# A change to a kernel

A Trainium2 kernel in raw Bass. Each change is traced through the code before it is run; then its result is given, and at the end why.

## The inputs

From the reference program:

~~~python
kernel_name = 'mk_decoder_postln_d1_seqx_r4_4de6a4'
~~~

The reference program's inputs, by name, type and shape:

~~~text
x: float32 [4, 512, 512]
itok_BxS_13_99985: int32 [4, 512]
ctx_2048: float32 [4, 512, 512]
L0_attn_Wq: float32 [512, 512]
L0_attn_Wk: float32 [512, 512]
L0_attn_Wv: float32 [512, 512]
L0_attn_Wo: float32 [512, 512]
L0_attn_Wg1: float32 [512, 32]
L0_attn_Wg2: float32 [32, 512]
L0_attn_norm_weight: float32 [512]
L0_ffn_gate_weight: float32 [128, 512]
L0_ffn_gate_up_proj: float32 [48, 384, 512]
L0_ffn_down_proj: float32 [48, 512, 192]
L0_ffn_old_to_new: int32 [128]
~~~

## The kernel

This version passes the check below. Parts that the changes do not touch are left out, as marked.

~~~python
from contextlib import ExitStack
import numpy as np
import concourse.bass as bass
from concourse import mybir
F32 = mybir.dt.float32
BF16 = mybir.dt.bfloat16
F16 = mybir.dt.float16
I32 = mybir.dt.int32
U32 = mybir.dt.uint32
ALU = mybir.AluOpType
ACT = mybir.ActivationFunctionType
AX = mybir.AxisListType
P = 128
D = 512
KC = D // P
NB, SEQ = 4, 512
CH = SEQ // P
TOK = NB * SEQ
NT = TOK // P
H, HD = 16, 32
# ... lines 21 to 27 left out
SLOT_T = NT + E1 - 1
SLOTS = SLOT_T * P
OLD, E2, TOPK = 128, 48, 8
FI = 192
CAP = 192
HALF = CAP // 2
NA, NBB = 12, 16
GE = 8
NG = E2 // GE
ROW = D + E2
SPARE = 2 * P
# ... lines 39 to 41 left out
def shape_constants():
# ... lines 43 to 58 left out
    c = {
# ... lines 60 to 62 left out
        "ids": (i[:, None] + P * np.arange(NT)[None, :]),
        "tile_no": np.broadcast_to(np.arange(SLOT_T), (P, SLOT_T)),
        "n_iota": np.broadcast_to(np.arange(E2), (P, E2)),
        "ab_iota": np.broadcast_to(np.concatenate([np.arange(NA), np.arange(NBB)]), (P, NA + NBB)),
        "place_no": (NBB * (np.arange(GE * NA)[:, None] % NA) + np.arange(NBB)[None, :]),
# ... lines 68 to 74 stand in the diff
        def sb(name, shape, dt=F32):
            return ctx.enter_context(nc.sbuf_tensor(name, shape, dt))
        def sem(name):
            return ctx.enter_context(nc.semaphore(name))
        def sem2(name):
            return [sem(name + "_even"), sem(name + "_odd")]
        arena = sb("arena", [P, ARENA])
        cut = [0]
        def take(name, shape, dt=F32):
            words = int(np.prod(shape[1:])) * mybir.dt.size(dt) // 4
            at, cut[0] = cut[0], cut[0] + (words + 7) // 8 * 8
            assert cut[0] <= ARENA, (name, cut[0])
            part = arena[0:shape[0], at:at + words]
            if dt != F32:
                part = part.bitcast(dt)
            axes = "abcd"[:len(shape) - 1]
            if len(axes) == 1:
                return part
            return part.rearrange(f"p ({' '.join(axes)}) -> p {' '.join(axes)}", **dict(zip(axes[1:], shape[2:])))
        x1_d = nc.dram_tensor("x1_rows", (TOK + SPARE, D), F32, kind="Internal").ap()
        x2_d = nc.dram_tensor("x2_rows", (TOK + SPARE, ROW), F32, kind="Internal").ap()
        y_d = nc.dram_tensor("y_rows", (TOK + SPARE, D), F32, kind="Internal").ap()
        token_of_slot_d = nc.dram_tensor("token_of_slot", (SLOTS, 1), I32, kind="Internal").ap()
        token_of_place_d = nc.dram_tensor("token_of_place", (E2 * CAP, 1), I32, kind="Internal").ap()
        eye = sb("eye", [P, P])
# ... lines 100 to 105 left out
        before = sb("before", [P, P])
# ... lines 107 to 117 left out
        ctxw = sb("ctxw", [P, E1, KC, D])
# ... lines 119 to 156 left out
        rank = sb("rank", [P, E1, NT])
        lot = sb("lot", [P, E1, NT])
        tiles = sb("tiles", [P, E1])
# ... lines 160 to 170 stand in the diff
        x1gT = sb("x1gT", [P, 2, KC, P])
        sig_s = sb("sig_s", [P, D])
        s_act = sb("s_act", [P, D])
        h1 = sb("h1", [P, D])
        h1T = sb("h1T", [P, KC, P])
        r2 = sb("r2", [P, D])
        stat2 = sb("stat2", [P, 6]); mv2 = sb("mv2", [P, 2]); ve2 = sb("ve2", [P, 1]); rstd2 = sb("rstd2", [P, 1])
        x2o = sb("x2o", [P, 2, ROW])
        x2T = sb("x2T", [P, KC, P])
# ... lines 180 to 183 left out
        logits = sb("logits", [P, E2])
        top8 = sb("top8", [P, TOPK])
        marked = sb("marked", [P, E2])
        neg_max = sb("neg_max", [P, 1])
        es = sb("es", [P, E2]); es1 = sb("es1", [P, E2]); es_inv = sb("es_inv", [P, E2])
# ... lines 189 to 207 left out
        hot_a = take("hot_a", [P, 2, NT, GE, NA], F16)
        hot_b = take("hot_b", [P, NT, GE, NBB], F16)
        hot_id = take("hot_id", [P, 2, NT, GE, NBB], F16)
        tab = take("tab", [GE * NA, GE, NBB])
        tab_r = take("tab_r", [GE * NA, NBB])
        tab_spare = take("tab_spare", [GE * NA, NBB])
# ... lines 214 to 219 stand in the diff
        xgT = take("xgT", [P, 2, KC, CAP])
        w_col = take("w_col", [HALF, 2, 2])
        sig_a = take("sig_a", [P, CAP]); sig_c = take("sig_c", [P, CAP])
        g_a = take("g_a", [P, CAP]); g_c = take("g_c", [P, CAP])
        h_a = take("h_a", [P, 2, CAP])
        h_c = take("h_c", [P, 2, CAP])
        ye = take("ye", [HALF, 2, 2, D])
# ... lines 227 to 231 left out
        ps = ctx.enter_context(nc.psum_tensor("ps", [P, 8, 512], F32))
        PQ, PK, PV, PT, PS0, PO, PM = 0, 1, 2, 3, 4, 6, 7
        consts_in = sem("consts_in"); gate_in = sem("gate_in"); ctx_in = sem("ctx_in"); wqkv_in = sem("wqkv_in")
        xT_in = [sem(f"xT_in{c}") for c in range(CH)]
        x_in = [sem(f"x_in{c}") for c in range(CH)]
        setup = sem("setup"); zeroed = sem("zeroed"); sort_v = sem("sort_v"); sort_p = sem("sort_p")
        slot_sorted = sem("slot_sorted"); slots_cleared = sem("slots_cleared"); slots_named = sem("slots_named")
        rows_cleared = sem("rows_cleared")
        v_made = sem("v_made"); q_made = sem("q_made"); k_made = sem("k_made")
        v_copied = sem("v_copied"); q_sig = sem("q_sig"); k_sig = sem("k_sig")
        q_silu = sem("q_silu"); k_silu = sem("k_silu")
        q_r1 = sem("q_r1"); k_r1 = sem("k_r1"); q_r2 = sem("q_r2"); k_r2 = sem("k_r2")
        q_rotated = sem("q_rotated"); k_rotated = sem("k_rotated"); k_decayed = sem("k_decayed")
        q_turned = sem("q_turned"); k_turned = sem("k_turned")
        qT_copied = sem("qT_copied"); qT_decayed = sem("qT_decayed"); kT_copied = sem("kT_copied")
        g1_made = sem("g1_made"); g1_copied = sem("g1_copied"); gate_made = sem("gate_made"); gate_sig = sem("gate_sig")
        scored = sem("scored"); masked = sem("masked")
        add_made = sem("add_made"); add_cut = sem("add_cut"); st_decayed = sem("st_decayed"); st_new = sem("st_new")
        o_made = sem("o_made"); o_gated = sem("o_gated"); squared = sem("squared"); ms_made = sem("ms_made")
        ms_plus = sem("ms_plus"); rms_made = sem("rms_made"); o_normed = sem("o_normed")
# ... lines 252 to 258 stand in the diff
        ve2_made = sem("ve2_made"); rstd2_made = sem("rstd2_made"); x2_made = sem("x2_made")
        x2_turned = sem("x2_turned"); x2T_copied = sem("x2T_copied"); lg_made = sem("lg_made")
        router_v = sem("router_v"); rstep = sem("weights_v"); w_inverted = sem("w_inverted"); es_made = sem("es_made"); routed = sem("routed"); x2_kept = sem2("x2_kept")
        pick_v = sem("pick_v"); pick_p = sem("pick_p")
        wnat_in = sem("wnat_in"); tab_v = sem("tab_v"); pos_made = sem("pos_made"); hot_made = sem("hot_made")
# ... lines 264 to 270 stand in the diff
        yf_in = sem2("yf_in"); r3_made = sem("r3_made"); stat3_made = sem("stat3_made"); mv3_made = sem("mv3_made")
        ve3_made = sem("ve3_made"); rstd3_made = sem("rstd3_made"); out_made = sem2("out_made"); out_kept = sem2("out_kept")
        CONSTS = [(eye, "eye"), (decay, "decay"), (dq, "dq"), (dk, "dk"), (lam, "lam"), (cos, "cos"), (sin, "sin"),
                  (block_diag, "block"), (before, "before"), (ids, "ids"), (tile_no, "tile_no"),
                  (n_iota, "n_iota"), (ab_iota, "ab_iota"), (diag8, "diag8"), (place_no, "place_no"), (spare_i, "spare"), (wg1, "wg1"), (wg2, "wg2"),
                  (nw, "nw"), (tok_i, "tok"), (wo, "wo")]
        CONSTS_IN = 16 * len(CONSTS)
        def whole(t):
            return t[(slice(None),) * len(t.shape)]
        def batches(eng, step):
            with eng.Fori(0, NB - 1) as b:
                step(b, False)
            step(NB - 1, True)
        def at_least(eng, s, n):
            if not (isinstance(n, int) and n <= 0):
# ... lines 286 to 305 stand in the diff
            for c in range(CH):
                sp.dma_start(xT[:, c], d["xT"][c]).then_inc(xT_in[c], 16)
                if c == 0:
                    for n in (2, 0, 1):
                        sp.dma_start(wqkv[:, :, n, :], d["wqkv"][:, :, n, :]).then_inc(wqkv_in, 16)
                    for t, name in CONSTS:
                        sp.dma_start(whole(t), d[name]).then_inc(consts_in, 16)
# ... lines 313 to 316 left out
            sp.dma_start(whole(ctxw), d["ctxw"]).then_inc(ctx_in, 16)
            sp.wait_ge(zeroed, 2)
            sp.wait_ge(consts_in, CONSTS_IN)
            for r in range(TOK, TOK + SPARE, P):
                sp.dma_start(x1_d[r:r + P, :], zero[:, :]).then_inc(rows_cleared, 16)
                sp.dma_start(x2_d[r:r + P, 0:D], zero[:, :]).then_inc(rows_cleared, 16)
                sp.dma_start(x2_d[r:r + P, D:ROW], zero[:, 0:E2]).then_inc(rows_cleared, 16)
                sp.dma_start(y_d[r:r + P, :], zero[:, :]).then_inc(rows_cleared, 16)
            sp.dma_start(token_of_slot_d.rearrange("(p j) a -> p (j a)", p=P), spare_i[:, :]).then_inc(slots_cleared, 16)
            for t in range(NT):
                sp.dma_start(y_d[t * P:(t + 1) * P, :], zero[:, :]).then_inc(y_cleared, 16)
            def a_batch(b, last):
                for c in range(CH):
                    t = 4 * b + c
                    if not last:
                        sp.wait_ge(g1_made, t + 1)
                        sp.dma_start(xT[:, c], d["xT"][bass.ds(t + CH, 1)].rearrange("a p k t -> (a p) k t")).then_inc(xT_in[c], 16)
                    for cc in ([c - 1] if c else []) + ([c] if c == CH - 1 else []):
                        tt = 4 * b + cc
                        sp.wait_ge(x1_made, tt + 1)
                        sp.dma_start(x1_d[bass.ds(P * tt, P), :], x1o[:, cc % 2, :]).then_inc(x1_kept[cc % 2], 16)
# ... lines 338 to 373 stand in the diff
                for p in range(2):
                    t = 2 * i + p
                    sp.wait_ge(out_made[p], i)
                    sp.dma_start(yf[p], y_d[bass.ds(P * t, P), :]).then_inc(yf_in[p], 16)
                    sp.dma_start(xf[p], x2_d[bass.ds(P * t, P), 0:D]).then_inc(yf_in[p], 16)
        @block.tensor
        def _(pe):
# ... lines 381 to 414 left out
            def main(b, c, last):
# ... lines 416 to 453 left out
                first = True
                if c:
                    pe.wait_ge(st_new, 3 * b + c)
                    for g in range(G):
                        pe.matmul(ps[:, PO, g * P:(g + 1) * P], q_decT[:, g, :], state[:, (c - 1) % 2, g, :],
                                  start=first, stop=False, skip_group_check=True)
                        first = False
                for h in range(H):
                    m = pe.matmul(ps[:, PO, h * HD:(h + 1) * HD], weighted[:, h, :], v[:, c % 2, h * HD:(h + 1) * HD],
                                  start=first, stop=(h == H - 1), skip_group_check=True)
                    first = False
# ... lines 465 to 485 left out
            pe.wait_ge(sort_v, 5)
# ... lines 487 to 490 left out
            BT, BS, BH, BY, BX, BL = 0, 1, 3, 4, 6, 7
            def expert_of(j):
                return pe.value_load(eid_i[0:1, bass.ds(j, 1)], min_val=0, max_val=E1 - 1)
            def turn_x(p, k):
                pe.wait_ge(x1_got[p], 16 * (k + 1))
                at_least(pe, xg1_copied, 2 * k + p)
                for q in range(KC):
                    m = pe.transpose(ps[:, BT, q * P:(q + 1) * P], x1g[:, p, q * P:(q + 1) * P], eye[:, :])
                m.then_inc(xg1_turned, 1)
            def up(j, p, k):
                e = expert_of(j)
                pe.wait_ge(xg1_copied, 2 * k + p + 1)
                at_least(pe, h1_made[p], k)
                for q in range(KC):
# ... lines 505 to 526 stand in the diff
                    m = pe.transpose(ps[:, BX, q * P:(q + 1) * P], x2o[:, p, q * P:(q + 1) * P], eye[:, :])
                m.then_inc(x2_turned, 1)
                pe.wait_ge(x2T_copied, 2 * k + p + 1)
                at_least(pe, routed, 2 * k + p)
# ... lines 531 to 543 stand in the diff
                js = slice(half * NT // 2, (half + 1) * NT // 2)
                out = ps[:, half, 0:NT // 2 * E2]
                pe.matmul(out, before_b[:, :], sel[:, js, :].rearrange("p j n -> p (j n)"), start=True, stop=False)
                pe.matmul(out, ones_b[:, :], sel_before[:, js, :].rearrange("p j n -> p (j n)"),
                          start=False, stop=True).then_inc(pos_made, 1)
            for g in range(NG):
# ... lines 550 to 556 left out
            def c_turn(p, k):
                pe.wait_ge(got[p], 32 * (k + 1))
# ... lines 559 to 564 left out
            def c_up(p, k):
                pe.wait_ge(gu_in[p], 16 * (k + 1))
# ... lines 567 to 573 left out
            def c_down(p, k):
                pe.wait_ge(dn_in[p], 32 * (k + 1))
                pe.wait_ge(h_made, 2 * (2 * k + p + 1))
                at_least(pe, y_scaled[1 - p], 2 * (k + p))
                for h in range(2):
                    cols = slice(h * HALF, (h + 1) * HALF)
                    pe.matmul(ps[0:HALF, CY + h, :], h_a[:, p, cols], wdn[p][:, 0, :], start=True, stop=False)
# ... lines 581 to 587 stand in the diff
                if not last:
# ... lines 589 to 595 stand in the diff
            def copy_v(b, c):
                t = 4 * b + c
                act.wait_ge(v_made, t + 1)
                if not (isinstance(t, int) and t < 2):
                    act.wait_ge(o_made, t - 1)
                act.activation(v[:, c % 2, :], ps[:, PV, :], ACT.Copy).then_inc(v_copied, 1)
            def sigmoids(b, c, which):
# ... lines 603 to 606 left out
                act.activation(buf[:, :], ps[:, bank, :], ACT.Sigmoid).then_inc(done, 1)
            def main(b, c, last):
                t = 4 * b + c
                act.wait_ge(q_turned, t + 1)
                for j in range(HG):
                    rows = slice(j * HD, (j + 1) * HD)
# ... lines 613 to 615 left out
                act.activation(g1T[:, :], ps[0:RANK, PM, 0:P], ACT.Copy).then_inc(g1_copied, 1)
# ... lines 617 to 622 left out
                act.activation(whole(kT), ps[:, PT, :].rearrange("p (g t) -> p g t", g=G), ACT.Copy).then_inc(kT_copied, 1)
# ... lines 624 to 634 left out
            def a_batch(b, last):
                for c in range(CH):
                    main(b, c, last)
            batches(act, a_batch)
            BT, BS, BH, BX = 0, 1, 3, 6
            def front(p, k):
                act.wait_ge(xg1_turned, 2 * k + p + 1)
                act.activation(x1gT[:, p].rearrange("p k t -> p (k t)"), ps[:, BT, :], ACT.Copy).then_inc(xg1_copied, 1)
# ... lines 643 to 659 stand in the diff
                act.dma_start(wgu[p], d["gu"][bass.ds(n, 1)].rearrange("a p k o -> (a p) k o")).then_inc(gu_in[p], 16)
            def load_down(n, p, k):
                at_least(act, dn_made[p], k)
                act.dma_start(wdn[p][:, 0, :], d["dn"][bass.ds(n, 1), 0:P, :].rearrange("a p h -> (a p) h")).then_inc(dn_in[p], 16)
                act.dma_start(wdn[p][P // 2:P, 1, :], d["dn"][bass.ds(n, 1), P:FI, :].rearrange("a p h -> (a p) h")).then_inc(dn_in[p], 16)
            def copy_x(p, k):
                act.wait_ge(c_turned[p], k + 1)
                act.activation(xgT[:, p, 0:2, :], ps[:, CT, 0:2 * CAP].rearrange("p (q s) -> p q s", q=2), ACT.Copy)\
                   .then_inc(c_copied, 1)
            def scale_y(p, k):
                act.wait_ge(dn_made[p], k + 1)
                act.wait_ge(w_copied[p], k + 1)
# ... lines 672 to 678 stand in the diff
                act.activation(sig_c[0:P // 2, :], ps[0:P // 2, CG + 1, 0:CAP], ACT.Sigmoid).then_inc(c_sig, 1)
                if left == 2:
                    load_up(n + 2, p, k + 1)
                if not first:
                    scale_y(1 - p, k - (1 - p))
                if not last:
                    load_down(n + 1, 1 - p, k + p)
                if not last:
                    copy_x(1 - p, k + p)
            act.wait_ge(o_made, NT)
            load_up(0, 0, 0)
# ... lines 690 to 696 stand in the diff
                    act.wait_ge(out_made[p], i + 1)
                    act.dma_start(d["out"][bass.ds(P * (2 * i + p), P), :], out_t[p]).then_inc(out_kept[p], 16)
# ... lines 699 to 701 left out
        def _(dve):
# ... lines 703 to 705 left out
            dve.tensor_copy(tok_f[:, :], tok_i[:, :]).then_inc(sort_v, 1)
            dve.wait_ge(sort_v, 1)
            for e in range(E1 - 1):
                m = dve.tensor_scalar(ge[:, e, :], tok_f[:, :], float(PER * (e + 1)), None, ALU.is_ge)
            m.then_inc(sort_v, 1)
            dve.wait_ge(sort_v, 2)
            dve.tensor_scalar(onehot[:, 0, :], ge[:, 0, :], -1.0, 1.0, ALU.mult, ALU.add)
            dve.tensor_tensor(onehot[:, 1:E1 - 1, :], ge[:, 0:E1 - 2, :], ge[:, 1:E1 - 1, :], ALU.subtract)
            dve.tensor_copy(onehot[:, E1 - 1, :], ge[:, E1 - 2, :]).then_inc(sort_v, 1)
# ... lines 715 to 729 left out
            dve.tensor_tensor(whole(rank), whole(rank), whole(cum), ALU.add).then_inc(sort_v, 1)
            dve.wait_ge(sort_v, 8)
            dve.tensor_reduce(tiles[:, :], whole(lot), AX.X, ALU.add).then_inc(sort_v, 1)
            dve.tensor_tensor(whole(rank), whole(rank), whole(total), ALU.subtract).then_inc(sort_v, 1)
            dve.wait_ge(sort_v, 10)
            dve.tensor_tensor_scan(tiles_cum[:, :], ones[:, 0:E1], tiles[:, :], 0.0, ALU.mult, ALU.add).then_inc(sort_v, 1)
            dve.wait_ge(sort_v, 11)
            dve.tensor_tensor(start[:, :], tiles_cum[:, :], tiles[:, :], ALU.subtract).then_inc(sort_v, 1)
            dve.tensor_scalar(eid_f[:, :], tile_no[:, :], tiles_cum[:, 0:1], None, ALU.is_ge).then_inc(sort_v, 1)
            dve.wait_ge(sort_v, 13)
            dve.tensor_scalar(start[:, :], start[:, :], float(P), None, ALU.mult).then_inc(sort_v, 1)
            for e in range(1, E1 - 1):
                dve.wait_ge(sort_v, 13 + (e > 1))
                dve.scalar_tensor_tensor(eid_f[:, :], tile_no[:, :], tiles_cum[:, e:e + 1], eid_f[:, :], ALU.is_ge, ALU.add)\
                   .then_inc(sort_v, 1)
                dve.wait_ge(sort_v, 14 + e)
            dve.tensor_copy(eid_i[:, :], eid_f[:, :]).then_inc(slot_sorted, 1)
            for e in range(E1):
                m = dve.scalar_tensor_tensor(rank[:, e, :], rank[:, e, :], start[:, e:e + 1], onehot[:, e, :], ALU.add, ALU.mult)
            m.then_inc(sort_v, 1)
# ... lines 750 to 756 stand in the diff
            dve.tensor_scalar(kept_bias[:, :], ps[:, PS0, KC * E2:(KC + 1) * E2], -1.0, -NEG, ALU.add, ALU.mult).then_inc(pick_v, 1)
            def silu(b, c, which):
# ... lines 759 to 841 left out
            def a_batch(b, last):
                for c in range(CH):
                    main(b, c, last)
            batches(dve, a_batch)
            BS, BY, BL = 1, 4, 7
            def hidden(p, k):
                dve.wait_ge(s_sig, 2 * k + p + 1)
                at_least(dve, h1_made[1 - p], k + p)
                dve.tensor_tensor(s_act[:, :], ps[:, BS + p, :], sig_s[:, :], ALU.mult).then_inc(s_silu, 1)
# ... lines 851 to 870 stand in the diff
                dve.wait_ge(router_v, v0 + 1)
                settle(dve)
                dve.max(top8[:, :], logits[:, :]).then_inc(router_v, 1)
                dve.wait_ge(router_v, v0 + 2)
                settle(dve)
                dve.match_replace(marked[:, :], top8[:, :], logits[:, :], TAKEN).then_inc(router_v, 1)
                dve.tensor_scalar(neg_max[:, :], top8[:, 0:1], -1.0, None, ALU.mult).then_inc(router_v, 1)
                dve.wait_ge(router_v, v0 + 4)
                dve.tensor_scalar(not_chosen[:, :], marked[:, :], TAKEN / 2, -1.0, ALU.is_le, ALU.add).then_inc(rstep, 1)
                dve.wait_ge(es_made, 2 * k + p + 1)
                r0 = 5 * j
                dve.tensor_scalar(es1[:, :], es[:, :], -1.0, 1.0, ALU.mult, ALU.add).then_inc(rstep, 1)
                dve.wait_ge(rstep, r0 + 2)
                dve.reciprocal(es_inv[:, :], es1[:, :]).then_inc(rstep, 1)
                dve.wait_ge(rstep, r0 + 3)
                dve.tensor_tensor(expo[:, :], es[:, :], es_inv[:, :], ALU.mult).then_inc(rstep, 1)
                dve.wait_ge(rstep, r0 + 4)
                dve.scalar_tensor_tensor(chosen[:, :], marked[:, :], TAKEN / 2, expo[:, :], ALU.is_le, ALU.mult,
                                         accum_out=w_sum[:, :]).then_inc(rstep, 1)
                dve.wait_ge(rstep, r0 + 5)
                dve.reciprocal(w_inv[:, :], w_sum[:, :]).then_inc(w_inverted, 1)
# ... lines 892 to 899 stand in the diff
                dve.tensor_tensor(whole(tab), ps[0:GE * NA, 2 + g % 2, 0:GE * NBB].rearrange("r (n b) -> r n b", n=GE),
                                  diag8[:, :].unsqueeze(2).to_broadcast([GE * NA, GE, NBB]), ALU.mult).then_inc(tab_masked, 1)
                dve.wait_ge(tab_masked, g + 1)
                at_least(dve, tab_cut, g)
                dve.tensor_reduce(tab_r[:, :], whole(tab).rearrange("r n b -> r b n"), AX.X, ALU.add).then_inc(tab_summed, 1)
# ... lines 905 to 907 left out
                dve.scalar_tensor_tensor(tab_i[:, g, :], tab_r[:, :], float(TOK), tab_spare[:, :], ALU.add, ALU.add).then_inc(tab_cut, 1)
# ... lines 909 to 915 left out
            dve.tensor_scalar(whole(sel), whole(wnat), 0.0, None, ALU.is_ge).then_inc(tab_v, 1)
# ... lines 917 to 937 left out
            for g in range(NG):
# ... lines 939 to 948 left out
                dve.tensor_tensor(hot_id[:, g % 2].rearrange("p j n b -> p j (n b)"), whole(hot_b).rearrange("p j n b -> p j (n b)"),
                                  ids_h[:, :].unsqueeze(2).to_broadcast([P, NT, GE * NBB]), ALU.mult).then_inc(hot_made, 1)
# ... lines 951 to 955 left out
            def copy_x(n, p, k):
                dve.wait_ge(c_turned[p], k + 1)
                dve.tensor_copy(xgT[:, p, 2:4, :], ps[:, CT + 1, 0:2 * CAP].rearrange("p (q s) -> p q s", q=2))\
                   .then_inc(c_copied, 1)
                at_least(dve, y_scaled[p], 2 * k)
                dve.tensor_copy(w_col[:, p, :], xg[:, p, :, bass.ds(n + D, 1)].rearrange("p h a -> p (h a)")).then_inc(w_copied[p], 1)
            def scale_y(p, k):
                dve.wait_ge(dn_made[p], k + 1)
                dve.wait_ge(w_copied[p], k + 1)
# ... lines 965 to 971 stand in the diff
                dve.tensor_tensor(g_c[HI, :], ps[LO, CG + 1, 0:CAP], sig_c[LO, :], ALU.mult).then_inc(g_made, 1)
                dve.wait_ge(g_made, 2 * (2 * k + p) + 1)
                at_least(dve, dn_made[p], k)
                dve.tensor_tensor(h_a[:, p, :], ps[:, CG, CAP:2 * CAP], g_a[:, :], ALU.mult).then_inc(h_made, 1)
                dve.wait_ge(g_made, 2 * (2 * k + p) + 2)
                dve.tensor_tensor(h_c[HI, p, :], ps[HI, CG + 1, 0:CAP], g_c[HI, :], ALU.mult).then_inc(h_made, 1)
                if not first:
                    scale_y(1 - p, k - (1 - p))
# ... lines 980 to 986 stand in the diff
                    t = 2 * i + p
                    dve.wait_ge(yf_in[p], 32 * (i + 1))
                    dve.tensor_tensor(r3[p], yf[p], xf[p], ALU.add).then_inc(r3_made, 1)
                    dve.wait_ge(r3_made, t + 1)
                    dve.bn_stats(stat3[:, :], r3[p]).then_inc(stat3_made, 1)
                    dve.wait_ge(stat3_made, t + 1)
                    settle(dve)
                    dve.bn_aggr(mv3[:, :], stat3[:, :]).then_inc(mv3_made, 1)
                    dve.wait_ge(rstd3_made, t + 1)
                    dve.wait_ge(out_kept[p], 16 * i)
                    dve.tensor_scalar(out_t[p], r3[p], mv3[:, 0:1], rstd3[:, 0:1], ALU.subtract, ALU.mult).then_inc(out_made[p], 1)
        @block.gpsimd
        def _(pool):
            pool.memset(minus_half[:, :], -0.5).then_inc(setup, 1)
            pool.memset(whole(q_blocks), 0.0).then_inc(zeroed, 1)
# ... lines 1002 to 1027 left out
            def main(b, c, last):
# ... lines 1029 to 1043 left out
                pool.tensor_scalar(ms_eps[:, :], ms[:, :], 1.0 / HD, RMS_EPS, ALU.mult, ALU.add).then_inc(ms_plus, 1)
                pool.wait_ge(ms_plus, t + 1)
                at_least(pool, o_normed, t)
                pool.tensor_tensor(rms_inv[:, :], ms_eps[:, :], minus_half[:, :], ALU.pow).then_inc(rms_made, 1)
                if c == CH - 1:
                    if not last:
# ... lines 1050 to 1056 stand in the diff
                                        in_=ids_i[:, j:j + 1], in_offset=None).then_inc(slots_named, 16)
            pool.wait_ge(setup, 2)
            rotate(0, 0, 0)
            rotate(0, 0, 1)
            def a_batch(b, last):
# ... lines 1062 to 1121 stand in the diff
                pool.tensor_scalar(ve3[:, :], mv3[:, 1:2], 1.0, LN_EPS, ALU.mult, ALU.add).then_inc(ve3_made, 1)
                pool.wait_ge(ve3_made, t + 1)
                pool.tensor_tensor(rstd3[:, :], ve3[:, :], minus_half[:, 0:1], ALU.pow).then_inc(rstd3_made, 1)
def kernel(**inputs):
# ... lines 1126 to 1129 left out
    def rows(w):
# ... lines 1131 to 1156 left out
~~~

## The check

Each version is built for the chip and then run in the instruction-level simulator with its race detector on. The run must end, and the outputs must be finite and agree with the reference within bounds. A version can fail by a data race, a semaphore race, a deadlock, NaN or inf, wrong values, a read of memory that it has not written, or a refusal by the build. The simulator fills memory that was never written with NaN and refuses most reads of bytes that still belong to an earlier tile.

## Change 1, to the kernel above

~~~diff
--- before.py
+++ after.py
@@ -68,7 +68,7 @@
         "diag8": (np.arange(GE * NA)[:, None] // NA == np.arange(GE)[None, :]),
     }
     c = {k: np.ascontiguousarray(v, dtype=f) for k, v in c.items()}
-    c["spare"] = (TOK + np.arange(SLOTS) % SPARE).astype(np.int32).reshape(P, SLOT_T)
+    c["spare"] = (TOK + i[:, None] + P * (np.arange(SLOT_T)[None, :] % 2)).astype(np.int32)
     return c
 def build(nc, d):
     with ExitStack() as ctx:
@@ -160,11 +160,14 @@
         tiles_cum = sb("tiles_cum", [P, E1])
         start = sb("start", [P, E1])
         dest = sb("dest", [P, NT])
+        slot_i = sb("slot_i", [P, NT], I32)
+        row_i = sb("row_i", [P, NT], I32)
         dest_i = sb("dest_i", [P, NT], U32)
         ids_i = sb("ids_i", [P, NT], I32)
         spare_i = sb("spare_i", [P, SLOT_T], I32)
         eid_f = sb("eid_f", [P, SLOT_T])
         eid_i = sb("eid_i", [P, SLOT_T], I32)
+        slot_token = sb("slot_token", [P, SLOT_T], I32)
         idx_g = sb("idx_g", [P, 2], I32)
         idx_s = sb("idx_s", [P, 2], I32)
         x1g = sb("x1g", [P, 2, D])
@@ -214,6 +217,7 @@
         tab_i = take("tab_i", [GE * NA, NG, NBB], I32)
         wgu = [wqkv[:, k, :, :].rearrange("p a b -> p (a b)").rearrange("p (k o) -> p k o", k=KC) for k in range(2)]
         wdn = [wqkv[:, 2 + k, 0:2, :] for k in range(2)]
+        place_token = take("place_token", [HALF, E2, 2], I32)
         cidx_g = take("cidx_g", [HALF, 2, 2], I32)
         cidx_s = take("cidx_s", [HALF, 2, 2], I32)
         xg = take("xg", [HALF, 2, 2, ROW])
@@ -252,7 +256,7 @@
         o_turned = sem("o_turned"); oT_copied = sem("oT_copied"); wo_made = sem("wo_made")
         r1_made = sem("r1_made"); stat1_made = sem("stat1_made"); mv1_made = sem("mv1_made")
         ve1_made = sem("ve1_made"); rstd1_made = sem("rstd1_made"); x1_made = sem("x1_made"); x1_kept = sem2("x1_kept")
-        idx_g_in = sem2("idx_g_in"); idx_s_in = sem2("idx_s_in"); x1_got = sem2("x1_got")
+        slot_token_in = sem("slot_token_in"); idx_g_set = sem("idx_g_set"); idx_s_set = sem("idx_s_set"); x1_got = sem2("x1_got")
         xg1_turned = sem("xg1_turned"); xg1_copied = sem("xg1_copied"); s_made = sem("s_made"); s_sig = sem("s_sig")
         s_silu = sem("s_silu"); h1_made = sem2("h1_made"); h1_turned = sem("h1_turned"); h1_copied = sem("h1_copied")
         y1_made = sem("y1_made"); r2_made = sem2("r2_made"); stat2_made = sem("stat2_made"); mv2_made = sem("mv2_made")
@@ -264,7 +268,7 @@
         tab_made = sem("tab_made"); tab_cut = sem("tab_cut"); places_kept = sem("places_kept")
         c_half = sem("c_half"); tstep = sem("place_v"); hot_b_made = sem("hot_b_made")
         tab_masked = sem("tab_masked"); tab_summed = sem("tab_summed"); tab_spared = sem("tab_spared"); passed = sem("passed")
-        gu_in = sem2("gu_in"); dn_in = sem2("dn_in"); cg_in = sem2("cg_in"); cs_in = sem2("cs_in")
+        gu_in = sem2("gu_in"); dn_in = sem2("dn_in"); place_token_in = sem("place_token_in"); cg_set = sem("cg_set"); cs_set = sem("cs_set")
         got = sem2("got"); c_turned = sem2("c_turned"); c_copied = sem("c_copied"); w_copied = sem2("w_copied")
         gu_made = sem2("gu_made"); c_sig = sem("c_sig"); g_made = sem("g_made"); h_made = sem("h_made")
         dn_made = sem2("dn_made"); y_scaled = sem2("y_scaled"); y_added = sem2("y_added"); y_cleared = sem("y_cleared")
@@ -286,20 +290,22 @@
                 eng.wait_ge(s, n)
         def settle(eng):
             eng.sem_inc(passed, 1)
+        def is_first(n):
+            return isinstance(n, int) and n == 0
         def tails_before(b, c):
             return 4 * b + (c if c == 0 else c - 1)
-        def slot_tiles(eng, step):
-            with eng.Fori(0, SLOT_T // 2) as i:
-                step(2 * i, 0, i, i)
-                step(2 * i + 1, 1, i, i + 1)
-            step(SLOT_T - 1, 0, SLOT_T // 2, None)
-        def experts(eng, step):
+        def units(eng, count, step):
+            pairs = (count - 3) // 2
             step(0, 0, 0, 2)
-            with eng.Fori(0, (E2 - 4) // 2) as i:
+            with eng.Fori(0, pairs) as i:
                 step(2 * i + 1, 1, i, 2)
                 step(2 * i + 2, 0, i + 1, 2)
-            for n in range(E2 - 3, E2):
-                step(n, n % 2, n // 2, min(E2 - 1 - n, 2))
+            for n in range(2 * pairs + 1, count):
+                step(n, n % 2, n // 2, min(count - 1 - n, 2))
+        def before_it(p, k):
+            return 1 - p, k - (1 - p)
+        def after_it(p, k):
+            return 1 - p, k + p
         block = ctx.enter_context(nc.Block())
         @block.sync
         def _(sp):
@@ -338,36 +344,18 @@
                         if not last:
                             sp.dma_start(x_res[:, cc, :], d["x"][bass.ds(P * (tt + CH), P), :]).then_inc(x_in[cc], 16)
             batches(sp, a_batch)
-            def slot_idx(j, p, k):
-                at_least(sp, x1_got[p], 16 * k)
-                src = token_of_slot_d[bass.ds(P * j, P), :]
-                sp.dma_start(idx_g[:, p:p + 1], src).then_inc(idx_g_in[p], 16)
-                at_least(sp, x2_kept[p], 16 * k)
-                sp.dma_start(idx_s[:, p:p + 1], src).then_inc(idx_s_in[p], 16)
             sp.wait_ge(slots_named, 16 * NT)
-            with sp.Fori(0, SLOT_T // 2) as i:
-                slot_idx(2 * i, 0, i)
-                slot_idx(2 * i + 1, 1, i)
-            slot_idx(SLOT_T - 1, 0, SLOT_T // 2)
+            sp.dma_start(slot_token[:, :], token_of_slot_d.rearrange("(p j) a -> p (j a)", p=P)).then_inc(slot_token_in, 16)
             sp.wait_ge(x2_kept[0], 16 * (SLOT_T - SLOT_T // 2))
             sp.wait_ge(x2_kept[1], 16 * (SLOT_T // 2))
             sp.dma_start(whole(wnat), x2_d[0:TOK, D:ROW].rearrange("(j p) n -> p j n", p=P)).then_inc(wnat_in, 16)
             for g in range(NG):
+                rows = slice(g * GE * CAP, (g + 1) * GE * CAP)
                 sp.wait_ge(tab_cut, g + 1)
-                sp.dma_start(token_of_place_d[g * GE * CAP:(g + 1) * GE * CAP, :].rearrange("(r b) a -> r (b a)", b=NBB),
-                             tab_i[:, g, :]).then_inc(places_kept, 16)
-            sp.wait_ge(places_kept, 16 * NG)
-            def expert_idx(n, p, k):
-                src = token_of_place_d[bass.ds(CAP * n, CAP), :].rearrange("(p h) a -> p (h a)", h=2)
-                at_least(sp, got[p], 32 * k)
-                sp.dma_start(cidx_g[:, p, :], src).then_inc(cg_in[p], 16)
-                at_least(sp, y_added[p], 32 * k)
-                sp.dma_start(cidx_s[:, p, :], src).then_inc(cs_in[p], 16)
-            expert_idx(0, 0, 0)
-            expert_idx(1, 1, 0)
-            with sp.Fori(1, E2 // 2) as i:
-                expert_idx(2 * i, 0, i)
-                expert_idx(2 * i + 1, 1, i)
+                sp.dma_start(token_of_place_d[rows, :].rearrange("(r b) a -> r (b a)", b=NBB), tab_i[:, g, :]).then_inc(places_kept, 16)
+                sp.wait_ge(places_kept, 16 * (g + 1))
+                sp.dma_start(place_token[:, g * GE:(g + 1) * GE, :],
+                             token_of_place_d[rows, :].rearrange("(n p h) a -> p n (h a)", n=GE, h=2)).then_inc(place_token_in, 16)
             for p in range(2):
                 sp.wait_ge(y_added[p], 32 * (E2 // 2))
             with sp.Fori(0, NT // 2) as i:
@@ -505,22 +493,7 @@
                     m = pe.matmul(ps[:, BS + p, :], x1gT[:, p, q, :], ctxw[:, bass.ds(e, 1), q, :].rearrange("p a n -> p (a n)"),
                                   start=(q == 0), stop=(q == KC - 1))
                 m.then_inc(s_made, 1)
-            def b_tile(j, p, k, next_k):
-                e = expert_of(j)
-                pe.wait_ge(h1_made[p], k + 1)
-                for q in range(KC):
-                    m = pe.transpose(ps[:, BH, q * P:(q + 1) * P], h1[:, q * P:(q + 1) * P], eye[:, :])
-                m.then_inc(h1_turned, 1)
-                if next_k is not None:
-                    turn_x(1 - p, next_k)
-                pe.wait_ge(h1_copied, 2 * k + p + 1)
-                at_least(pe, r2_made[p], k)
-                for q in range(KC):
-                    m = pe.matmul(ps[:, BY + p, :], h1T[:, q, :], ctxw[:, bass.ds(e, 1), q, :].rearrange("p a n -> p (a n)"),
-                                  start=(q == 0), stop=(q == KC - 1))
-                m.then_inc(y1_made, 1)
-                if next_k is not None:
-                    up(j + 1, 1 - p, next_k)
+            def route(p, k):
                 pe.wait_ge(x2_made, 2 * k + p + 1)
                 at_least(pe, x2T_copied, 2 * k + p)
                 for q in range(KC):
@@ -531,13 +504,32 @@
                 for q in range(KC):
                     m = pe.matmul(ps[:, BL, 0:E2], x2T[:, q, :], router[:, q, :], start=(q == 0), stop=(q == KC - 1))
                 m.then_inc(lg_made, 1)
+            def b_tile(j, p, k, left):
+                if not is_first(j):
+                    route(*before_it(p, k))
+                e = expert_of(j)
+                pe.wait_ge(h1_made[p], k + 1)
+                for q in range(KC):
+                    m = pe.transpose(ps[:, BH, q * P:(q + 1) * P], h1[:, q * P:(q + 1) * P], eye[:, :])
+                m.then_inc(h1_turned, 1)
+                if left:
+                    turn_x(*after_it(p, k))
+                pe.wait_ge(h1_copied, 2 * k + p + 1)
+                at_least(pe, r2_made[p], k)
+                for q in range(KC):
+                    m = pe.matmul(ps[:, BY + p, :], h1T[:, q, :], ctxw[:, bass.ds(e, 1), q, :].rearrange("p a n -> p (a n)"),
+                                  start=(q == 0), stop=(q == KC - 1))
+                m.then_inc(y1_made, 1)
+                if left:
+                    up(j + 1, *after_it(p, k))
             pe.wait_ge(r1_made, NT)
             pe.wait_ge(o_gated, NT)
             pe.wait_ge(slot_sorted, 1)
             pe.wait_ge(ctx_in, 16)
             turn_x(0, 0)
             up(0, 0, 0)
-            slot_tiles(pe, b_tile)
+            units(pe, SLOT_T, b_tile)
+            route((SLOT_T - 1) % 2, (SLOT_T - 1) // 2)
             pe.wait_ge(tab_v, 17)
             pe.wait_ge(c_half, 2)
             for half in range(2):
@@ -581,7 +573,7 @@
                     m = pe.matmul(ps[0:HALF, CY + h, :], h_c[P - FI + P:P, p, cols], wdn[p][P - FI + P:P, 1, :], start=False, stop=True)
                 m.then_inc(dn_made[p], 1)
             def c_expert(n, p, k, left):
-                first, last = isinstance(n, int) and n == 0, left == 0
+                first, last = is_first(n), left == 0
                 c_up(p, k)
                 if not first:
                     c_down(1 - p, k - (1 - p))
@@ -589,7 +581,7 @@
                     c_turn(1 - p, k + p)
             pe.wait_ge(tab_cut, NG)
             c_turn(0, 0)
-            experts(pe, c_expert)
+            units(pe, E2, c_expert)
             c_down(1, E2 // 2 - 1)
         @block.scalar
         def _(act):
@@ -643,17 +635,25 @@
                 act.wait_ge(s_made, 2 * k + p + 1)
                 at_least(act, s_silu, 2 * k + p)
                 act.activation(sig_s[:, :], ps[:, BS + p, :], ACT.Sigmoid).then_inc(s_sig, 1)
-            def b_tile(j, p, k, next_k):
+            def copy_x2(p, k):
+                act.wait_ge(x2_turned, 2 * k + p + 1)
+                act.activation(whole(x2T).rearrange("p k t -> p (k t)"), ps[:, BX, :], ACT.Copy).then_inc(x2T_copied, 1)
+            def exps(p, k):
+                act.wait_ge(router_v, 4 * (2 * k + p) + 4)
+                act.activation(es[:, :], logits[:, :], ACT.Sigmoid, bias=neg_max[:, 0:1]).then_inc(es_made, 1)
+            def b_tile(j, p, k, left):
+                if not is_first(j):
+                    copy_x2(*before_it(p, k))
                 act.wait_ge(h1_turned, 2 * k + p + 1)
                 act.activation(whole(h1T).rearrange("p k t -> p (k t)"), ps[:, BH, :], ACT.Copy).then_inc(h1_copied, 1)
-                if next_k is not None:
-                    front(1 - p, next_k)
-                act.wait_ge(x2_turned, 2 * k + p + 1)
-                act.activation(whole(x2T).rearrange("p k t -> p (k t)"), ps[:, BX, :], ACT.Copy).then_inc(x2T_copied, 1)
-                act.wait_ge(router_v, 4 * j + 4)
-                act.activation(es[:, :], logits[:, :], ACT.Sigmoid, bias=neg_max[:, 0:1]).then_inc(es_made, 1)
+                if not is_first(j):
+                    exps(*before_it(p, k))
+                if left:
+                    front(*after_it(p, k))
             front(0, 0)
-            slot_tiles(act, b_tile)
+            units(act, SLOT_T, b_tile)
+            copy_x2((SLOT_T - 1) % 2, (SLOT_T - 1) // 2)
+            exps((SLOT_T - 1) % 2, (SLOT_T - 1) // 2)
             CT, CG, CY = 0, 2, 4
             def load_up(n, p, k):
                 at_least(act, gu_made[p], k)
@@ -672,7 +672,7 @@
                 at_least(act, y_added[p], 32 * k)
                 act.activation(ye[:, p, 0, :], ps[0:HALF, CY, :], ACT.Copy, scale=w_col[:, p, 0:1]).then_inc(y_scaled[p], 1)
             def c_expert(n, p, k, left):
-                first, last = isinstance(n, int) and n == 0, left == 0
+                first, last = is_first(n), left == 0
                 act.wait_ge(gu_made[p], k + 1)
                 at_least(act, h_made, 2 * (2 * k + p))
                 act.activation(sig_a[:, :], ps[:, CG, 0:CAP], ACT.Sigmoid)
@@ -690,7 +690,7 @@
             load_down(0, 0, 0)
             load_up(1, 1, 0)
             copy_x(0, 0)
-            experts(act, c_expert)
+            units(act, E2, c_expert)
             scale_y(1, E2 // 2 - 1)
             with act.Fori(0, NT // 2) as i:
                 for p in range(2):
@@ -750,7 +750,12 @@
             dve.wait_ge(sort_v, 17)
             dve.tensor_reduce(dest[:, :], whole(rank).rearrange("p e j -> p j e"), AX.X, ALU.add).then_inc(sort_v, 1)
             dve.wait_ge(sort_v, 18)
-            dve.tensor_copy(dest_i[:, :], dest[:, :]).then_inc(sort_v, 1)
+            dve.tensor_copy(slot_i[:, :], dest[:, :]).then_inc(sort_v, 1)
+            dve.wait_ge(sort_v, 19)
+            dve.tensor_single_scalar(row_i[:, :], slot_i[:, :], P - 1, ALU.bitwise_and)
+            dve.tensor_single_scalar(slot_i[:, :], slot_i[:, :], 7, ALU.arith_shift_right).then_inc(sort_v, 1)
+            dve.wait_ge(sort_v, 20)
+            dve.scalar_tensor_tensor(dest_i[:, :], row_i[:, :], float(SLOT_T), slot_i[:, :], ALU.mult, ALU.add).then_inc(sort_v, 1)
             dve.tensor_copy(ids_i[:, :], ids[:, :]).then_inc(sort_v, 1)
             dve.wait_ge(pick_p, 1)
             dve.tensor_copy(whole(router).rearrange("p k n -> p (k n)"), ps[:, PS0, 0:KC * E2]).then_inc(pick_v, 1)
@@ -851,20 +856,8 @@
                 dve.wait_ge(s_silu, 2 * k + p + 1)
                 at_least(dve, h1_turned, 2 * k + p)
                 dve.tensor_tensor(h1[:, :], ps[:, BS + p, :], s_act[:, :], ALU.mult).then_inc(h1_made[p], 1)
-            def b_tile(j, p, k, next_k):
-                dve.wait_ge(y1_made, 2 * k + p + 1)
-                at_least(dve, x2_made, 2 * k + p)
-                dve.tensor_tensor(r2[:, :], ps[:, BY + p, :], x1g[:, p, :], ALU.add).then_inc(r2_made[p], 1)
-                dve.wait_ge(r2_made[p], k + 1)
-                dve.bn_stats(stat2[:, :], r2[:, :]).then_inc(stat2_made, 1)
-                dve.wait_ge(stat2_made, 2 * k + p + 1)
-                settle(dve)
-                dve.bn_aggr(mv2[:, :], stat2[:, :]).then_inc(mv2_made, 1)
-                if next_k is not None:
-                    hidden(1 - p, next_k)
-                dve.wait_ge(rstd2_made, 2 * k + p + 1)
-                at_least(dve, x2_kept[p], 16 * k)
-                dve.tensor_scalar(x2o[:, p, 0:D], r2[:, :], mv2[:, 0:1], rstd2[:, 0:1], ALU.subtract, ALU.mult).then_inc(x2_made, 1)
+            def route(p, k):
+                j = 2 * k + p
                 v0 = 4 * j
                 dve.wait_ge(lg_made, 2 * k + p + 1)
                 dve.tensor_tensor(logits[:, :], ps[:, BL, 0:E2], kept_bias[:, :], ALU.add).then_inc(router_v, 1)
@@ -892,8 +885,25 @@
                 dve.wait_ge(w_inverted, j + 1)
                 dve.scalar_tensor_tensor(x2o[:, p, D:ROW], chosen[:, :], w_inv[:, 0:1], not_chosen[:, :], ALU.mult, ALU.add)\
                    .then_inc(routed, 1)
+            def b_tile(j, p, k, left):
+                if not is_first(j):
+                    route(*before_it(p, k))
+                dve.wait_ge(y1_made, 2 * k + p + 1)
+                at_least(dve, x2_made, 2 * k + p)
+                dve.tensor_tensor(r2[:, :], ps[:, BY + p, :], x1g[:, p, :], ALU.add).then_inc(r2_made[p], 1)
+                dve.wait_ge(r2_made[p], k + 1)
+                dve.bn_stats(stat2[:, :], r2[:, :]).then_inc(stat2_made, 1)
+                dve.wait_ge(stat2_made, 2 * k + p + 1)
+                settle(dve)
+                dve.bn_aggr(mv2[:, :], stat2[:, :]).then_inc(mv2_made, 1)
+                dve.wait_ge(rstd2_made, 2 * k + p + 1)
+                at_least(dve, x2_kept[p], 16 * k)
+                dve.tensor_scalar(x2o[:, p, 0:D], r2[:, :], mv2[:, 0:1], rstd2[:, 0:1], ALU.subtract, ALU.mult).then_inc(x2_made, 1)
+                if left:
+                    hidden(*after_it(p, k))
             hidden(0, 0)
-            slot_tiles(dve, b_tile)
+            units(dve, SLOT_T, b_tile)
+            route((SLOT_T - 1) % 2, (SLOT_T - 1) // 2)
             def cut_table(g):
                 dve.wait_ge(tab_made, g + 1)
                 at_least(dve, tab_summed, g)
@@ -965,7 +975,7 @@
                 at_least(dve, y_added[p], 32 * k)
                 dve.tensor_scalar(ye[:, p, 1, :], ps[0:HALF, CY + 1, :], w_col[:, p, 1:2], None, ALU.mult).then_inc(y_scaled[p], 1)
             def c_expert(n, p, k, left):
-                first, last = isinstance(n, int) and n == 0, left == 0
+                first, last = is_first(n), left == 0
                 dve.wait_ge(c_sig, 2 * k + p + 1)
                 at_least(dve, h_made, 2 * (2 * k + p))
                 dve.tensor_tensor(g_a[:, :], ps[:, CG, 0:CAP], sig_a[:, :], ALU.mult).then_inc(g_made, 1)
@@ -980,7 +990,7 @@
                 if not last:
                     copy_x(n + 1, 1 - p, k + p)
             copy_x(0, 0, 0)
-            experts(dve, c_expert)
+            units(dve, E2, c_expert)
             scale_y(1, E2 // 2 - 1)
             with dve.Fori(0, NT // 2) as i:
                 for p in range(2):
@@ -1050,7 +1060,7 @@
                         rotate(b + 1, 0, 0)
                         rotate(b + 1, 0, 1)
                     rstd1_of(t)
-            pool.wait_ge(sort_v, 20)
+            pool.wait_ge(sort_v, 22)
             pool.wait_ge(slots_cleared, 16)
             for j in range(NT):
                 pool.indirect_dma_start(out=token_of_slot_d, out_offset=bass.IndirectOffsetOnAxis(ap=dest_i[:, j:j + 1], axis=0),
@@ -1062,60 +1072,71 @@
                 for c in range(CH):
                     main(b, c, last)
             batches(pool, a_batch)
-            def gather(p, k):
+            def gather(j, p, k):
                 at_least(pool, r2_made[p], k)
-                pool.wait_ge(idx_g_in[p], 16 * (k + 1))
-                pool.wait_ge(rows_cleared, 4 * 16 * SPARE // P)
+                at_least(pool, x1_got[p], 16 * k)
+                pool.tensor_copy(idx_g[:, p:p + 1], slot_token[:, bass.ds(j, 1)]).then_inc(idx_g_set, 1)
+                pool.wait_ge(idx_g_set, 2 * k + p + 1)
                 settle(pool)
                 pool.indirect_dma_start(out=x1g[:, p, :], out_offset=None, in_=x1_d,
                                         in_offset=bass.IndirectOffsetOnAxis(ap=idx_g[:, p:p + 1].bitcast(U32), axis=0)).then_inc(x1_got[p], 16)
-            def b_tile(j, p, k, next_k):
-                if next_k is not None:
-                    gather(1 - p, next_k)
+            def scatter(j, p, k):
+                at_least(pool, x2_kept[p], 16 * k)
+                pool.tensor_copy(idx_s[:, p:p + 1], slot_token[:, bass.ds(j, 1)]).then_inc(idx_s_set, 1)
+                pool.wait_ge(idx_s_set, 2 * k + p + 1)
+                pool.wait_ge(routed, 2 * k + p + 1)
+                settle(pool)
+                pool.indirect_dma_start(out=x2_d, out_offset=bass.IndirectOffsetOnAxis(ap=idx_s[:, p:p + 1].bitcast(U32), axis=0),
+                                        in_=x2o[:, p, :], in_offset=None).then_inc(x2_kept[p], 16)
+            def b_tile(j, p, k, left):
+                if not is_first(j):
+                    scatter(j - 1, *before_it(p, k))
                 pool.wait_ge(mv2_made, 2 * k + p + 1)
                 settle(pool)
                 pool.tensor_scalar(ve2[:, :], mv2[:, 1:2], 1.0, LN_EPS, ALU.mult, ALU.add).then_inc(ve2_made, 1)
                 pool.wait_ge(ve2_made, 2 * k + p + 1)
                 pool.tensor_tensor(rstd2[:, :], ve2[:, :], minus_half[:, 0:1], ALU.pow).then_inc(rstd2_made, 1)
-                pool.wait_ge(routed, 2 * k + p + 1)
-                pool.wait_ge(idx_s_in[p], 16 * (k + 1))
-                pool.wait_ge(rows_cleared, 4 * 16 * SPARE // P)
-                settle(pool)
-                pool.indirect_dma_start(out=x2_d, out_offset=bass.IndirectOffsetOnAxis(ap=idx_s[:, p:p + 1].bitcast(U32), axis=0),
-                                        in_=x2o[:, p, :], in_offset=None).then_inc(x2_kept[p], 16)
+                if left == 2:
+                    gather(j + 2, p, k + 1)
+            pool.wait_ge(slot_token_in, 16)
+            pool.wait_ge(rows_cleared, 4 * 16 * SPARE // P)
             pool.wait_ge(x1_kept[0], 16 * NT // 2)
             pool.wait_ge(x1_kept[1], 16 * NT // 2)
-            gather(0, 0)
-            slot_tiles(pool, b_tile)
-            def c_gather(p, k):
+            gather(0, 0, 0)
+            gather(1, 1, 0)
+            units(pool, SLOT_T, b_tile)
+            scatter(SLOT_T - 1, (SLOT_T - 1) % 2, (SLOT_T - 1) // 2)
+            def c_gather(n, p, k):
                 at_least(pool, w_copied[p], k)
                 at_least(pool, c_turned[p], k)
-                pool.wait_ge(cg_in[p], 16 * (k + 1))
-                pool.wait_ge(rows_cleared, 4 * 16 * SPARE // P)
+                at_least(pool, got[p], 32 * k)
+                pool.tensor_copy(cidx_g[:, p, :], place_token[:, bass.ds(n, 1), :].rearrange("p a h -> p (a h)")).then_inc(cg_set, 1)
+                pool.wait_ge(cg_set, 2 * k + p + 1)
                 settle(pool)
                 for h in range(2):
                     pool.indirect_dma_start(out=xg[:, p, h, :], out_offset=None, in_=x2_d,
                                             in_offset=bass.IndirectOffsetOnAxis(ap=cidx_g[:, p, h:h + 1].bitcast(U32), axis=0))\
                         .then_inc(got[p], 16)
-            def c_scatter(p, k):
+            def c_scatter(n, p, k):
+                at_least(pool, y_added[p], 32 * k)
+                pool.tensor_copy(cidx_s[:, p, :], place_token[:, bass.ds(n, 1), :].rearrange("p a h -> p (a h)")).then_inc(cs_set, 1)
+                pool.wait_ge(cs_set, 2 * k + p + 1)
                 pool.wait_ge(y_scaled[p], 2 * (k + 1))
-                pool.wait_ge(cs_in[p], 16 * (k + 1))
                 at_least(pool, y_added[1 - p], 32 * (k + p))
-                pool.wait_ge(rows_cleared, 4 * 16 * SPARE // P)
                 settle(pool)
                 for h in range(2):
                     pool.indirect_dma_start(out=y_d, out_offset=bass.IndirectOffsetOnAxis(ap=cidx_s[:, p, h:h + 1].bitcast(U32), axis=0),
                                             in_=ye[:, p, h, :], in_offset=None, compute_op=ALU.add).then_inc(y_added[p], 16)
             def c_expert(n, p, k, left):
-                first, last = isinstance(n, int) and n == 0, left == 0
-                if not last:
-                    c_gather(1 - p, k + p)
-                if not first:
-                    c_scatter(1 - p, k - (1 - p))
+                if left:
+                    c_gather(n + 1, *after_it(p, k))
+                if not is_first(n):
+                    c_scatter(n - 1, *before_it(p, k))
+            pool.wait_ge(place_token_in, 16 * NG)
             pool.wait_ge(y_cleared, 16 * NT)
-            c_gather(0, 0)
-            experts(pool, c_expert)
-            c_scatter(1, E2 // 2 - 1)
+            c_gather(0, 0, 0)
+            units(pool, E2, c_expert)
+            c_scatter(E2 - 1, 1, E2 // 2 - 1)
             with pool.Fori(0, NT) as t:
                 pool.wait_ge(mv3_made, t + 1)
                 settle(pool)
~~~

### Trace

1. Hunks in order.
- `spare` becomes TOK + i + 128*(j%2).
- New SBUF tensors `slot_i`, `row_i`, `slot_token`, and arena view `place_token` (96 words).
- Semaphores `idx_g_in`, `idx_s_in`, `cg_in`, `cs_in` give way to `slot_token_in`, `idx_g_set`, `idx_s_set`, `place_token_in`, `cg_set`, `cs_set`.
- `slot_tiles` and `experts` become `units`, with `is_first`, `before_it`, `after_it`.
- SP: one load of `slot_token`, eight of `place_token`; the per-tile index loads go.
- PE, ACT, DVE: the routing of tile j-1 moves to the front of tile j (banks BX=6, BL=7).
- DVE sort: `slot_i`, `row_i`, and a new `dest_i` computation.
- Pool: waits for `sort_v` 22, copies indices itself, gathers two tiles ahead, scatters one tile late.

2. What is E1? `start` brings `sort_v` to 14, the loop adds E1-2, `rank` adds one, and the next wait is 17, so E1=4 and SLOT_T=19. New counts: `dest` 18, `slot_i` 19, shift 20, `dest_i` 21, `ids_i` 22. `pool.wait_ge(sort_v, 22)` agrees.

3. Is the slot permutation consistent? `dest_i` = (slot & 127)*19 + (slot >> 7). Slot 128 goes to 1 and slot 2431 to 127*19+18 = 2431, in bounds. The load "(p j) a -> p (j a)" puts slot 128j+p at [p, j]. Spare rows in tile j are TOK+p+128*(j%2), the old slot%256 mapping. The values are right, and all are below 2^24.

4. Order inside the sort hunk. `slot_i` is written at 19 and waited for. Then come `dve.tensor_single_scalar(row_i[:, :], slot_i[:, :], P - 1, ALU.bitwise_and)`, with no increment, and at once `dve.tensor_single_scalar(slot_i[:, :], slot_i[:, :], 7, ALU.arith_shift_right)`, which overwrites what the first still reads. No wait stands between them: the last satisfied value is 19, posted before either. Is the read-before-overwrite ordered? The Trainium skill's VectorE page describes a pipeline flush and warns that it is not a data-visibility fence; it measures read-after-write as unsafe and does not say that an overwrite after a read counts as ordered.

5. How does the rest of the kernel treat this hazard on DVE? `at_least(dve, tab_summed, g)` precedes the rewrite of `tab`, whose reader is a DVE reduce. `at_least(dve, h1_made[1 - p], k + p)` precedes the rewrite of `s_act`, read only by the DVE product. `at_least(dve, h_made, 2 * (2 * k + p))` guards `g_a` the same way, and `at_least(dve, tab_cut, g)` guards `tab_r`. Each of these orders a DVE write behind a DVE read. The new pair has nothing comparable. Missing increments on a first instruction occur elsewhere (`ge`, `onehot`), but those pairs write disjoint bytes and do not rewrite an operand. The finding stays open as a write against an unordered read of `slot_i`.

6. Does `dest_i` see `row_i`? `wait_ge(sort_v, 20)` is posted by the later instruction of an in-order queue, the `ge` idiom. That closes the row read, not the overwrite.

7. `units(19)`: pairs = 8, step 0, then 1..16, then 17 (p=1, k=8, left 1) and 18 (p=0, k=9, left 0). For 48: pairs = 22, steps 1..44, then 45, 46, 47 with left 2, 1, 0. `before_it(1,k)=(0,k)`, `before_it(0,k)=(1,k-1)`, `after_it(1,k)=(0,k+1)`. All indices match.

8. Deadlock, first trips. Pool issues gathers 0 and 1. PE tile 0: transposes, `turn_x(1)`, y1, up(1). ACT tile 0: h1T, front(1). DVE tile 0: r2, `x2_made` 1, hidden(1). Tile 1: PE route(0) needs `x2T_copied` 1, and ACT opens with `copy_x2(0)`. DVE route(0) needs `es_made` 1; ACT posts it after `h1_turned` 2, which PE reaches because `h1_made[1]` is already 1 from tile 0. Then `routed` 1 frees Pool's scatter(0), and DVE goes on to `mv2_made` 2. No cycle.

9. Middle and last trips. DVE tile 10 (p=0, k=5) wants `x2_kept[0]` 80, that is scatters 0,2,4,6,8; scatter 8 is issued in Pool tile 9. Gather j+2 runs only at left == 2, so tiles 0..16 issue 2..18. The tail scatter(18, 0, 9) waits `routed` 19, supplied by the tail DVE route. The loops drain.

10. Reuse in the pipelined stages. `x2o[:, p]` is rewritten after `x2_kept[p]`. BL is rewritten after `routed`, BX after `x2T_copied`. `x2T` is rewritten after `x2_turned`, behind the earlier logits matmul in PE order. BH is free because PE waited `h1_copied` before y1 of the previous tile. `x1g[:, p]` is refilled after `r2_made[p]`, and x1gT behind the prior `up`. `mv2` and `rstd2` are held by `at_least(dve, x2_made, ...)`.

11. Pool index copies. `idx_g_set` runs 1..19 in gather order; gather(j+2) waits 2(k+1)+p+1 = j+3. The old DMA reading `idx_g` is closed by `x1_got[p]` at 16k, `idx_s` by `x2_kept[p]`. `cidx_g` is closed by `got[p]` 32k and `cidx_s` by `y_added[p]` 32k. SBUF to SBUF int32 copies on GpSimd touch no PSUM. The removed per-step `rows_cleared` waits are replaced by one before gather(0).

12. `place_token`: 8*192 = 1536 rows split as n=8, p=96, h=2, matching the old "(p h)". SP waits `places_kept` 16(g+1) before each read, and Pool waits 16*NG in total. ARENA stands in left-out lines, so its margin cannot be formed; growth is 96 words.

13. Weighing: the pipeline rework closes on counts and reuse. One place does not close, the in-place shift of `slot_i` behind an unwaited DVE read. It is met early, in the sort setup, and values would likely still be right, so a report would come from the race detector. If that detector takes DVE queue order as enough for an overwrite after a read, the version passes; the passing code's own waits of that kind speak against it. The forecast is a data race on `slot_i`.

Verdict before the run: it fails with a data race (chance of passing: 45 in 100).

### Result

The version passed the check.

## Why change 1 passed

A near version failed with a semaphore race:

~~~text
SemaphoreRace: SP (I-247) waits for semaphore $208 places_kept >= 16, which can be met by SP (I-235) (incremented it to 16) and also by SP (I-245) (incremented it to 96): on hardware the wait may pass after either.
~~~

From that version to this one:

~~~diff
--- before.py
+++ after.py
@@ -351,12 +351,10 @@
             sp.dma_start(whole(wnat), x2_d[0:TOK, D:ROW].rearrange("(j p) n -> p j n", p=P)).then_inc(wnat_in, 16)
             for g in range(NG):
+                rows = slice(g * GE * CAP, (g + 1) * GE * CAP)
                 sp.wait_ge(tab_cut, g + 1)
-                sp.dma_start(token_of_place_d[g * GE * CAP:(g + 1) * GE * CAP, :].rearrange("(r b) a -> r (b a)", b=NBB),
-                             tab_i[:, g, :]).then_inc(places_kept, 16)
-            for g in range(NG):
+                sp.dma_start(token_of_place_d[rows, :].rearrange("(r b) a -> r (b a)", b=NBB), tab_i[:, g, :]).then_inc(places_kept, 16)
                 sp.wait_ge(places_kept, 16 * (g + 1))
                 sp.dma_start(place_token[:, g * GE:(g + 1) * GE, :],
-                             token_of_place_d[g * GE * CAP:(g + 1) * GE * CAP, :].rearrange("(n p h) a -> p n (h a)", n=GE, h=2))\
-                    .then_inc(place_token_in, 16)
+                             token_of_place_d[rows, :].rearrange("(n p h) a -> p n (h a)", n=GE, h=2)).then_inc(place_token_in, 16)
             for p in range(2):
                 sp.wait_ge(y_added[p], 32 * (E2 // 2))
~~~

The version most easily breaks where `token_of_place_d` is written and read back through one counter, `places_kept`. All six table writes (`NG = E2 // GE` = 6) increment it by 16. The near version issued them in one loop and waited in a second, so up to six were in flight when `sp.wait_ge(places_kept, 16)` ran. The message names I-235, which brought the count to 16, and I-245, which brought it to 96: either could meet the wait, so 16 did not prove that group 0 had landed.

Here `sp.wait_ge(places_kept, 16 * (g + 1))` stands between the write of group g and the write of group g+1. At each wait only one increment is outstanding, so 16, 32, up to 96 each name one write. The deciding rule comes from the message, and the Trainium skill's DMA page says the same: two DMAs in flight on one semaphore can fill the count before the first has landed.

`place_token_in` may have several loads in flight, but Pool waits only for the total, `16 * NG`. The slot path likewise waits for `16 * NT` before it reads back. The unwaited pair on `slot_i` was accepted by the detector. The shift itself reads the same view of `slot_i` that it overwrites in place; nothing printed gives the reason.

On a chip. No chip run of this version is shown, and a pass in the simulator leaves that open.

The trace in hindsight. Steps 4 and 5 went wrong. Step 4 did not weigh that the shift itself reads the view of `slot_i` that it overwrites: `row_i` takes `slot_i` as input, and the shift then rewrites `slot_i` in place. Step 5 took waits such as `at_least(dve, tab_summed, g)` as proof that the overwrite needs one; a wait that is present does not show that it is required. The true dependence, `dest_i` on both results, is covered by `dve.wait_ge(sort_v, 20)`. Step 13 turned this into the forecast.

Step 12 reached the real risk but only noted that SP waits for `places_kept`. It did not ask which increments can meet each value. The printed loop shows the wait ahead of the next write. Step 1 also miscounted: NG is 48 / 8 = 6, so SP makes six loads of `place_token`, not eight; the slip did not affect the verdict. The recounts of `sort_v` (22), SLOT_T (19), the `units` trips and the scatter counts hold. The passing version contains the overwrite that the trace blamed, and it was not reported there.

To carry over. When several DMAs increment one semaphore, check at each wait for a partial count that every increment it does not count is ordered after the wait or after the increments it counts. The skill's stale-read warning on VectorE is about a read after a write; it does not say that an overwrite after a read counts as ordered, so the accepted pair on `slot_i` is no rule for other overwrites.
